# Reordered turn-block matmuls, target one-hots moved wholly to the Scalar engine, and a finer-grained load of the last expert's second weight matrix

A Trainium2 kernel in raw Bass, reviewed for correctness before it was run.

## The reference

~~~python
import numpy as np
import jax
import jax.numpy as jnp
def _softmax(x, axis=-1):
    return jax.nn.softmax(x, axis=axis)
def _gelu(x):
    return jax.nn.gelu(x, approximate=True)
def _silu(x):
    return jax.nn.silu(x)
def _sigmoid(x):
    return jax.nn.sigmoid(x)
def _layernorm(x, axis=-1, eps=1e-05):
    m = jnp.mean(x, axis=axis, keepdims=True)
    v = jnp.var(x, axis=axis, keepdims=True)
    return (x - m) / jnp.sqrt(v + eps)
def _scatter_add(tgt, idx, src, axis=0):
    return tgt.at[idx].add(src)
def _segment_sum(src, seg, n):
    return jax.ops.segment_sum(src, seg, n)
kernel_name = 'mk_gnn_ffn_d2_gnn_r16_1f936d'
def setup_inputs(seed: int=0):
    np.random.seed(seed)
    _w = jnp.asarray
    def _rec_inputs():
        import jax
        import jax.numpy as jnp
        _gk = jax.random.key(seed)
        x = -7.329e-05 + 0.9999 * jax.random.normal(jax.random.fold_in(_gk, 1), (625, 512), jnp.float32)
        src = jax.random.randint(jax.random.fold_in(_gk, 2), (20000,), 0, 625, jnp.int32)
        dst = jax.random.randint(jax.random.fold_in(_gk, 3), (20000,), 0, 625, jnp.int32)
        _o = jnp.argsort(dst, stable=True)
        src = src[_o]
        dst = dst[_o]
        return (x, src, dst)
    x, src, dst = _rec_inputs()
    def _L0_gnn_setup():
        import jax, jax.numpy as jnp
        import numpy as np
        N_NODES = 6250
        N_EDGES = 100000
        IN_CH = 512
        HID_CH = 128
        def _gcn_conv(x, edge_index, W_conv, b_conv):
            N = x.shape[0]
            loop = jnp.arange(N, dtype=edge_index.dtype)
            row = jnp.concatenate([edge_index[0], loop])
            col = jnp.concatenate([edge_index[1], loop])
            ones = jnp.ones(row.shape[0], dtype=x.dtype)
            deg = jax.ops.segment_sum(ones, col, num_segments=N)
            deg_inv_sqrt = jnp.where(deg > 0, jax.lax.rsqrt(deg), 0.0)
            norm = deg_inv_sqrt[row] * deg_inv_sqrt[col]
            h = x @ W_conv
            msg = h[row] * norm[:, None]
            out = jax.ops.segment_sum(msg, col, num_segments=N)
            return out + b_conv
        key = jax.random.key(seed)
        k1, k2, k3, k4, k5, k6 = jax.random.split(key, 6)
        x = jax.random.normal(k1, (N_NODES, IN_CH), dtype=jnp.float32)
        edge_index = jax.random.randint(k2, (2, N_EDGES), 0, N_NODES, dtype=jnp.int64)
        W_conv = jax.random.normal(k3, (IN_CH, HID_CH), dtype=jnp.float32) / np.sqrt(IN_CH)
        b_conv = jnp.zeros((HID_CH,), dtype=jnp.float32)
        W_lin = jax.random.normal(k4, (HID_CH, IN_CH), dtype=jnp.float32) / np.sqrt(HID_CH)
        b_lin = jnp.zeros((IN_CH,), dtype=jnp.float32)
        return {'x': x, 'edge_index': edge_index, 'W_conv': W_conv, 'b_conv': b_conv, 'W_lin': W_lin, 'b_lin': b_lin}
    _L0_gnn_all = _L0_gnn_setup()
    _L0_gnn_in = {k: v for k, v in _L0_gnn_all.items() if k in ('W_conv', 'b_conv', 'W_lin', 'b_lin')}
    del _L0_gnn_all
    def _L0_ffn_setup():
        import jax, jax.numpy as jnp
        import numpy as np
        MARK_AX, OP_ADD, OP_SUB = (0, 1, 2)
        ALU_LO, ALU_HI = (16, 32)
        AX_CARRY_LO, AX_CARRY_HI = (48, 64)
        OPCODE_BASE = 80
        OUTPUT_LO, OUTPUT_HI, CARRY = (128, 144, 160)
        NIB_A, NIB_B, OP_START = (0, 1, 10)
        RESULT, CARRY_OUT = (100, 101)
        GE_POS, GE_DIM = (8, 160)
        OPC_ADD, OPC_SUB = (25, 26)
        B, S, D = (8, 256, 512)
        def _decode_nibble(x, base):
            return jnp.argmax(x[..., base:base + 16] > 0.5, axis=-1).astype(x.dtype)
        def _pipeline(h, W, b):
            for i in range(3):
                h = jnp.einsum('bspd,od->bspo', h, W[i]) + b[i]
                if i < 2:
                    h = jax.nn.relu(h)
            return h
        key = jax.random.key(seed)
        kx, k1, k2, k3, k4 = jax.random.split(key, 5)
        x_bd = jax.random.uniform(kx, (B, S, D), dtype=jnp.float32)
        Wa = jax.random.normal(k1, (3, GE_DIM, GE_DIM), dtype=jnp.float32) * 0.05
        ba = jax.random.normal(k2, (3, GE_DIM), dtype=jnp.float32) * 0.05
        Ws = jax.random.normal(k3, (3, GE_DIM, GE_DIM), dtype=jnp.float32) * 0.05
        bs = jax.random.normal(k4, (3, GE_DIM), dtype=jnp.float32) * 0.05
        return {'x_bd': x_bd, 'Wa': Wa, 'ba': ba, 'Ws': Ws, 'bs': bs}
    _L0_ffn_all = _L0_ffn_setup()
    _L0_ffn_in = {k: v for k, v in _L0_ffn_all.items() if k in ('Wa', 'ba', 'Ws', 'bs')}
    del _L0_ffn_all
    def _L1_gnn_setup():
        import jax, jax.numpy as jnp
        import numpy as np
        N_NODES = 3125
        N_EDGES = 50000
        HIDDEN = 512
        LAYERS = 3
        key = jax.random.key(seed)
        k1, k2, k3 = jax.random.split(key, 3)
        x = jax.random.normal(k1, (N_NODES, HIDDEN), dtype=jnp.float32)
        edge_index = jax.random.randint(k2, (2, N_EDGES), 0, N_NODES, dtype=jnp.int64)
        W = jax.random.normal(k3, (LAYERS, HIDDEN, HIDDEN), dtype=jnp.float32) / np.float32(np.sqrt(HIDDEN))
        b = jnp.zeros((LAYERS, HIDDEN), dtype=jnp.float32)
        return {'x': x, 'edge_index': edge_index, 'W': W, 'b': b}
    _L1_gnn_all = _L1_gnn_setup()
    _L1_gnn_in = {k: v for k, v in _L1_gnn_all.items() if k in ('W', 'b')}
    del _L1_gnn_all
    def _L1_ffn_setup():
        import jax, jax.numpy as jnp
        import numpy as np
        DIM = 512
        DEPTH = 4
        E = 2 ** DEPTH
        HID = 4 * DIM
        B, S = (8, 256)
        def _fff_forward(x, Wr, br, W1, b1, W2, b2):
            Bb, Ss, D = x.shape
            E_ = W1.shape[0]
            depth = int(np.log2(E_))
            xf = x.reshape(-1, D)
            N = xf.shape[0]
            leaf = jnp.zeros((N,), jnp.int32)
            for d in range(depth):
                off = 2 ** d - 1
                cnt = 2 ** d
                logits = xf @ Wr[off:off + cnt].T + br[off:off + cnt]
                sel = jnp.take_along_axis(logits, leaf[:, None], axis=1)[:, 0]
                leaf = leaf * 2 + (sel > 0).astype(jnp.int32)
            onehot = jax.nn.one_hot(leaf, E_, dtype=xf.dtype)
            def body(acc, params):
                w1, bb1, w2, bb2, m = params
                h = jax.nn.gelu(xf @ w1 + bb1, approximate=False)
                y = h @ w2 + bb2
                return (acc + m[:, None] * y, None)
            out, _ = jax.lax.scan(body, jnp.zeros_like(xf), (W1, b1, W2, b2, onehot.T))
            return out.reshape(Bb, Ss, D)
        key = jax.random.key(seed)
        ks = jax.random.split(key, 7)
        sc_in = 1.0 / np.sqrt(DIM)
        sc_hid = 1.0 / np.sqrt(HID)
        return {'x': jax.random.normal(ks[0], (B, S, DIM), jnp.float32), 'Wr': jax.random.normal(ks[1], (E - 1, DIM), jnp.float32) * sc_in, 'br': jax.random.normal(ks[2], (E - 1,), jnp.float32) * 0.01, 'W1': jax.random.normal(ks[3], (E, DIM, HID), jnp.float32) * sc_in, 'b1': jax.random.normal(ks[4], (E, HID), jnp.float32) * 0.01, 'W2': jax.random.normal(ks[5], (E, HID, DIM), jnp.float32) * sc_hid, 'b2': jax.random.normal(ks[6], (E, DIM), jnp.float32) * 0.01}
    _L1_ffn_all = _L1_ffn_setup()
    _L1_ffn_in = {k: v for k, v in _L1_ffn_all.items() if k in ('Wr', 'br', 'W1', 'b1', 'W2', 'b2')}
    del _L1_ffn_all
    return {'x': x, 'src': src, 'dst': dst, 'L0_gnn_W_conv': _L0_gnn_in['W_conv'], 'L0_gnn_b_conv': _L0_gnn_in['b_conv'], 'L0_gnn_W_lin': _L0_gnn_in['W_lin'], 'L0_gnn_b_lin': _L0_gnn_in['b_lin'], 'L0_ffn_Wa': _L0_ffn_in['Wa'], 'L0_ffn_ba': _L0_ffn_in['ba'], 'L0_ffn_Ws': _L0_ffn_in['Ws'], 'L0_ffn_bs': _L0_ffn_in['bs'], 'L1_gnn_W': _L1_gnn_in['W'], 'L1_gnn_b': _L1_gnn_in['b'], 'L1_ffn_Wr': _L1_ffn_in['Wr'], 'L1_ffn_br': _L1_ffn_in['br'], 'L1_ffn_W1': _L1_ffn_in['W1'], 'L1_ffn_b1': _L1_ffn_in['b1'], 'L1_ffn_W2': _L1_ffn_in['W2'], 'L1_ffn_b2': _L1_ffn_in['b2']}
def reference(x, src, dst, L0_gnn_W_conv, L0_gnn_b_conv, L0_gnn_W_lin, L0_gnn_b_lin, L0_ffn_Wa, L0_ffn_ba, L0_ffn_Ws, L0_ffn_bs, L1_gnn_W, L1_gnn_b, L1_ffn_Wr, L1_ffn_br, L1_ffn_W1, L1_ffn_b1, L1_ffn_W2, L1_ffn_b2):
    import jax
    import jax.numpy as jnp
    def _L0_gnn_ref(x, edge_index, W_conv, b_conv, W_lin, b_lin):
        import jax, jax.numpy as jnp
        import numpy as np
        N_NODES = 6250
        N_EDGES = 100000
        IN_CH = 512
        HID_CH = 128
        def _gcn_conv(x, edge_index, W_conv, b_conv):
            N = x.shape[0]
            loop = jnp.arange(N, dtype=edge_index.dtype)
            row = jnp.concatenate([edge_index[0], loop])
            col = jnp.concatenate([edge_index[1], loop])
            ones = jnp.ones(row.shape[0], dtype=x.dtype)
            deg = jax.ops.segment_sum(ones, col, num_segments=N)
            deg_inv_sqrt = jnp.where(deg > 0, jax.lax.rsqrt(deg), 0.0)
            norm = deg_inv_sqrt[row] * deg_inv_sqrt[col]
            h = x @ W_conv
            msg = h[row] * norm[:, None]
            out = jax.ops.segment_sum(msg, col, num_segments=N)
            return out + b_conv
        h = _gcn_conv(x, edge_index, W_conv, b_conv)
        return h @ W_lin + b_lin
    def _L0_ffn_ref(x_bd, Wa, ba, Ws, bs):
        import jax, jax.numpy as jnp
        import numpy as np
        MARK_AX, OP_ADD, OP_SUB = (0, 1, 2)
        ALU_LO, ALU_HI = (16, 32)
        AX_CARRY_LO, AX_CARRY_HI = (48, 64)
        OPCODE_BASE = 80
        OUTPUT_LO, OUTPUT_HI, CARRY = (128, 144, 160)
        NIB_A, NIB_B, OP_START = (0, 1, 10)
        RESULT, CARRY_OUT = (100, 101)
        GE_POS, GE_DIM = (8, 160)
        OPC_ADD, OPC_SUB = (25, 26)
        B, S, D = (8, 256, 512)
        def _decode_nibble(x, base):
            return jnp.argmax(x[..., base:base + 16] > 0.5, axis=-1).astype(x.dtype)
        def _pipeline(h, W, b):
            for i in range(3):
                h = jnp.einsum('bspd,od->bspo', h, W[i]) + b[i]
                if i < 2:
                    h = jax.nn.relu(h)
            return h
        x = x_bd
        Bsz, seq, _ = x.shape
        x_ge = jnp.zeros((Bsz, seq, GE_POS, GE_DIM), dtype=x.dtype)
        x_ge = x_ge.at[..., 0, NIB_A].set(_decode_nibble(x, ALU_LO))
        x_ge = x_ge.at[..., 1, NIB_A].set(_decode_nibble(x, ALU_HI))
        x_ge = x_ge.at[..., 0, NIB_B].set(_decode_nibble(x, AX_CARRY_LO))
        x_ge = x_ge.at[..., 1, NIB_B].set(_decode_nibble(x, AX_CARRY_HI))
        x_ge = x_ge.at[..., :, OP_START + OPC_ADD].set(x[..., OPCODE_BASE + OPC_ADD][..., None])
        x_ge = x_ge.at[..., :, OP_START + OPC_SUB].set(x[..., OPCODE_BASE + OPC_SUB][..., None])
        mark = x[..., MARK_AX] > 0.5
        m_add = mark & (x[..., OP_ADD] > 0.5)
        m_sub = mark & ~(x[..., OP_ADD] > 0.5) & (x[..., OP_SUB] > 0.5)
        active = (m_add | m_sub).astype(x.dtype)
        y_add = _pipeline(x_ge, Wa, ba)
        y_sub = _pipeline(x_ge, Ws, bs)
        y = jnp.where(m_add[..., None, None], y_add, jnp.where(m_sub[..., None, None], y_sub, x_ge))
        res_lo = jnp.clip(jnp.round(y[..., 0, RESULT]), 0, 15).astype(jnp.int32)
        res_hi = jnp.clip(jnp.round(y[..., 1, RESULT]), 0, 15).astype(jnp.int32)
        oh_lo = jax.nn.one_hot(res_lo, 16, dtype=x.dtype) * active[..., None]
        oh_hi = jax.nn.one_hot(res_hi, 16, dtype=x.dtype) * active[..., None]
        carry = (jnp.round(y[..., 1, CARRY_OUT]) > 0.5).astype(x.dtype) * active
        out = x
        out = out.at[..., OUTPUT_LO:OUTPUT_LO + 16].add(2.0 * oh_lo)
        out = out.at[..., OUTPUT_HI:OUTPUT_HI + 16].add(2.0 * oh_hi)
        out = out.at[..., CARRY].add(carry)
        return out
    def _L1_gnn_ref(x, edge_index, W, b):
        import jax, jax.numpy as jnp
        import numpy as np
        N_NODES = 3125
        N_EDGES = 50000
        HIDDEN = 512
        LAYERS = 3
        n = x.shape[0]
        loops = jnp.arange(n, dtype=edge_index.dtype)
        src = jnp.concatenate([edge_index[0], loops])
        dst = jnp.concatenate([edge_index[1], loops])
        deg = jax.ops.segment_sum(jnp.ones_like(dst, dtype=x.dtype), dst, num_segments=n)
        dis = jax.lax.rsqrt(jnp.maximum(deg, 1.0))
        norm = (dis[src] * dis[dst])[:, None]
        for l in range(W.shape[0]):
            h = x @ W[l]
            msg = h[src] * norm
            agg = jax.ops.segment_sum(msg, dst, num_segments=n) + b[l]
            x = jax.nn.relu(agg)
        return x
    def _L1_ffn_ref(x, Wr, br, W1, b1, W2, b2):
        import jax, jax.numpy as jnp
        import numpy as np
        DIM = 512
        DEPTH = 4
        E = 2 ** DEPTH
        HID = 4 * DIM
        B, S = (8, 256)
        def _fff_forward(x, Wr, br, W1, b1, W2, b2):
            Bb, Ss, D = x.shape
            E_ = W1.shape[0]
            depth = int(np.log2(E_))
            xf = x.reshape(-1, D)
            N = xf.shape[0]
            leaf = jnp.zeros((N,), jnp.int32)
            for d in range(depth):
                off = 2 ** d - 1
                cnt = 2 ** d
                logits = xf @ Wr[off:off + cnt].T + br[off:off + cnt]
                sel = jnp.take_along_axis(logits, leaf[:, None], axis=1)[:, 0]
                leaf = leaf * 2 + (sel > 0).astype(jnp.int32)
            onehot = jax.nn.one_hot(leaf, E_, dtype=xf.dtype)
            def body(acc, params):
                w1, bb1, w2, bb2, m = params
                h = jax.nn.gelu(xf @ w1 + bb1, approximate=False)
                y = h @ w2 + bb2
                return (acc + m[:, None] * y, None)
            out, _ = jax.lax.scan(body, jnp.zeros_like(xf), (W1, b1, W2, b2, onehot.T))
            return out.reshape(Bb, Ss, D)
        return _fff_forward(x, Wr, br, W1, b1, W2, b2)
    edge_index = jnp.stack([src, dst])
    x = x + _L0_gnn_ref(_layernorm(x, axis=-1), edge_index, L0_gnn_W_conv, L0_gnn_b_conv, L0_gnn_W_lin, L0_gnn_b_lin)
    x = x + _L0_ffn_ref(_layernorm(x, axis=-1)[None], L0_ffn_Wa, L0_ffn_ba, L0_ffn_Ws, L0_ffn_bs)[0]
    x = x + _L1_gnn_ref(_layernorm(x, axis=-1), edge_index, L1_gnn_W, L1_gnn_b)
    x = x + _L1_ffn_ref(_layernorm(x, axis=-1)[None], L1_ffn_Wr, L1_ffn_br, L1_ffn_W1, L1_ffn_b1, L1_ffn_W2, L1_ffn_b2)[0]
    return x
_drawn_inputs = setup_inputs
def setup_inputs(seed=0):
    import zlib
    import numpy as np
    out = dict(_drawn_inputs(seed))
    spreads = {'L0_gnn_b_conv': (0.0, 0.1), 'L0_gnn_b_lin': (0.0, 0.1), 'L1_gnn_b': (0.0, 0.1)}
    factors = {'L1_ffn_b1': 8.0, 'L1_ffn_b2': 8.0}
    for name, (base, spread) in spreads.items():
        noise = np.random.default_rng([zlib.crc32(name.encode()), seed]).standard_normal(out[name].shape)
        drawn = base * np.exp(spread * noise) if base else spread * noise
        out[name] = jnp.asarray(drawn.astype(out[name].dtype))
    for name, factor in factors.items():
        out[name] = (out[name] * factor).astype(out[name].dtype)
    return out
~~~

## The kernel before

This version failed with a data race:

~~~text
PsumBankConflict: PSUM bank conflict (core 0): Activation READ(P) and the earlier PE WRITE(P) both use PSUM bank 1, partitions 0-31, and nothing orders them: the earlier instruction is PE instruction #447 and engine Activation is only synchronized with PE instructions through #446. Two engines may not access one 2048-byte PSUM bank within the same 32-partition quadrant at the same time, reads included and whether or not their bytes overlap (here partitions 0-124 on PE and 0-124 on Activation): the bank is one single-ported RAM per partition and the hardware does not arbitrate. On trn2 the NEFF runs to completion and NRT reports TRAINIUM_NC_ERROR_TYPE_PSUM_COLLISION (NRT_EXEC_COMPLETED_WITH_ERR, code 1004), a colliding read can return corrupted data and a colliding Activation or DVE write is mostly dropped; measured for every pairing of a PE write, an Activation read or write and a DVE read or write in one block, clean across quadrants and across banks. Order the two with a semaphore wait, or put them on different banks. (neuron-cc's scheduler fences such pairs, in a pass concourse does not run; Tile serializes the accesses to each PSUM bank.)
Prior Instruction I-2191 :  PE Matmult out=[dt.float32@P_set+512:[[4096, 125], [1, 125]]] in=[dt.float32@H_set+2392:[[2560, 126], [1, 125]], dt.float32@FB_set+1128:[[2504, 126], [1, 125]]] start_tensor_calc=True stop_tensor_calc=True tile_size=(128, 128) tile_position=(0, 0) 
[cut]
~~~

Parts that the change does not touch are left out, as marked.

~~~python
from contextlib import ExitStack
import numpy as np
import concourse.bass as bass
from concourse import mybir
F32 = mybir.dt.float32
BF16 = mybir.dt.bfloat16
F16 = mybir.dt.float16
I32 = mybir.dt.int32
U32 = mybir.dt.uint32
ALU = mybir.AluOpType
ACT = mybir.ActivationFunctionType
AX = mybir.AxisListType
N_NODES, DIM, N_EDGES = 625, 512, 20000
NCH = 5
NC = N_NODES // NCH
KD = DIM // 128
HALF = (N_NODES + 1) // 2
NPAD = 2 * HALF
HALVES = ((0, HALF), (HALF, N_NODES))
EPS = 1e-5
RING = 4
GROUP = RING * NC
EG = N_EDGES // GROUP
LAST = NC + 2
SW = NPAD + 2
DW = NC + 1
ACT_D = 3
GE = 160
GM, GT = 128, GE - 128
CASES = 4
NT = CASES + 1
NF = 5
RESULT = 100
FCOLS = 108
CHANGED = 162
NE, HID = 16, 2048
MH = HID // 128
SA, SB_ = 64, 32
ROWS = SA + SB_
FIXED = 4
LARGE = 10
MORE = (N_NODES - 1) // SA
MAX_PAIRS = NE // 2 + -(-MORE // 2)
TAB = 2 * MAX_PAIRS
ROUND = 12582912.0
EMPTY = 8192.0
def build(nc, x, src, dst, Wconv, bconv, Wlin, blin, Wa, ba, Ws, bs, Wg, bg, Wr, br, W1, b1, W2, b2, out):
    ctx = ExitStack()
    with ctx:
        ctx.enter_context(nc.allow_non_contiguous_dma(reason="small bias columns"))
        def sb(name, shape, dt=F32):
            return ctx.enter_context(nc.sbuf_tensor(name, shape, dt))
        def sem(name):
            return ctx.enter_context(nc.semaphore(name))
        w1_sb = [sb(f"w1_{b}", [128, KD, HID]) for b in range(2)]
        w2_sb = [sb(f"w2_{b}", [128, MH, DIM]) for b in range(2)]
        xs = sb("xs", [128, NCH, DIM])
        xn = sb("xn", [128, NCH, DIM])
        XT = sb("XT", [128, 4 * NPAD])
        H = sb("H", [128, NCH * DIM])
        FB = sb("FB", [128, 4 * NPAD])
        C = sb("C", [128, NCH, NPAD])
        G = sb("G", [128, KD * DIM])
        ident = sb("ident", [128, 128])
        ones = sb("ones", [128, 16])
        ones16 = sb("ones16", [128, 128], BF16)
        tri16 = sb("tri16", [128, 128], BF16)
        iota_i = XT[:, 1792:1792 + NPAD].bitcast(I32)
        rev_i = H[:, 1512:1512 + NCH * 64].bitcast(I32)
        part_i = H[:, 1840:1841].bitcast(I32)
        iota = sb("iota", [128, NPAD], F16)
        rev = sb("rev", [128, NCH, 64], F16)
        stats = sb("stats", [128, NCH, 6])
        mv = sb("mv", [128, NCH, 2])
        rstd = sb("rstd", [128, NCH])
        bconv_c = sb("bconv_c", [128, 1])
        bg_c = sb("bg_c", [128, 2, KD])
        bf_c = sb("bf_c", [128, NT])
        b3_c = sb("b3_c", [128, 1])
        br_b = sb("br_b", [128, 15])
        wr_T = sb("wr_T", [128, KD, 32])
        dis_c = sb("dis_c", [128, NCH])
        small = sb("small", [128, 760])
        ranges = sb("ranges", [1, 2, NCH], I32)
# ... lines 85 to 89 left out
        P = ctx.enter_context(nc.psum_tensor("P", [128, 8, 512], F32))
        x_dram = nc.dram_tensor("normed_rows", [N_NODES, DIM], F32, kind="Internal").ap()
        step_i = XT[:, 0:NCH * DW].bitcast(I32)
        step_at = G[:, 640:640 + NCH * DW // 2].bitcast(F16).rearrange("p (t n) -> p t n", t=NCH)
        step16 = G[:, 960:960 + DW // 2].bitcast(BF16)
        unstep = H[:, 2392:2392 + NC]
        disr = [H[0:NC, 1512 + b * DW:1512 + (b + 1) * DW] for b in range(2)]
        S = H[:, 0:RING * SW // 2].bitcast(BF16).rearrange("p (r n) -> p r n", r=RING)
        D = H[:, RING * SW // 2:RING * (SW + DW) // 2].bitcast(BF16).rearrange("p (r n) -> p r n", r=RING)
        assert RING * (SW + DW) // 2 <= 1512
        loops = G[:, 0:NCH * NC].bitcast(BF16)
        ident16 = loops[0:NC, GROUP:GROUP + NC]
# ... lines 102 to 107 left out
        blin_b = H[:, 640:640 + DIM]
        ct = [FB[0:DW, b * 628:b * 628 + GROUP + LAST] for b in range(2)]
        XTn = XT[:, :].rearrange("p (k n) -> p k n", k=KD)
        Hn = H[:, :].rearrange("p (c n) -> p c n", c=NCH)
# ... lines 112 to 178 left out
        s_w2_two = sem("w2_in_tile2_quarter")
        s_w1_two, s_w2_end, s_w1q = sem("w1_in_tiles2_5"), sem("w2_in_end"), sem("tile0_w1_block_used")
        s_w2 = [[sem(f"w2_in{b}_{h}") for h in range(2)] for b in range(2)]
        s_iota, s_ident, s_rev, s_ones, s_loops, s_winz = (sem(n) for n in
# ... lines 183 to 220 left out
        ALL_CHUNKS = ((0, NCH),)
        LAST_CHUNKS = ((0, 3), (3, 4), (4, 5))
# ... lines 223 to 226 left out
        def _(sp):
# ... lines 228 to 265 left out
            for b in range(2):
# ... lines 267 to 269 left out
                for h in range(2):
                    sp.dma_start(w2_sb[b][:, 8 * h:8 * h + 8, :],
                                 W2[b, h * HID // 2:(h + 1) * HID // 2, :].rearrange("(p m) n -> p m n", p=128)).then_inc(s_w2[b][h], 16)
            sp.wait_ge(s_blk, NCH)
# ... lines 274 to 299 left out
            sp.wait_ge(s_ga, 4 * KD + NCH)
            sp.dma_start(b1_nat, b1.rearrange("e (h n) -> (e h) n", h=2)).then_inc(s_b1, 16)
            first_of_two(1)
            sp.wait_ge(s_ost, 16 * 2 * NCH)
            first_of_two(2)
            sp.wait_ge(s_lgT, 2)
            sp.dma_start(w2_two, W2[2, 0:HID // 2, :].rearrange("(p m) n -> p m n", p=128)[:, 0:4, :]).then_inc(s_w2_two, 16)
            sp.wait_ge(s_xst, 16 * 2 * NCH)
            sp.wait_ge(s_xrow, 1)
            first_of_two(3)
            for k in range(KD):
                if k < KD - 1:
                    sp.wait_ge(s_w1q, k + 1)
                else:
                    sp.wait_ge(s_h, 2)
                sp.dma_start(w1_sb[0][:, k, :], w1_block(3, k)).then_inc(s_w1[0][k // 2], 16)
            sp.wait_ge(s_table, 1)
            load_end = sp.value_load(npairs_t[0:1, 1:2], min_val=NE // 2 - 2, max_val=MAX_PAIRS - 2)
            def expert(i):
                return sp.value_load(tab[0:1, bass.ds(i, 1)], min_val=0, max_val=NE - 1)
            e = expert(4)
            for k in range(KD):
                j, r = k // 2, k % 2
                if k < KD - 1:
                    sp.wait_ge(s_w1q, KD - 1 + k + 1)
                else:
                    sp.wait_ge(s_h, 4)
                sp.dma_start(w1_sb[1][:, k, :], W1[bass.ds(e, 1), j * 256:(j + 1) * 256, :].rearrange("a (p r) n -> p (a r) n", r=2)[:, r, :]).then_inc(s_w1[1][j], 16)
            for q in range(1, 4):
                h, r = q // 2, q % 2
                sp.wait_ge(s_l2, q + 1)
                sp.dma_start(w2_sb[0][:, 4 * q:4 * q + 4, :],
                             W2[2, h * HID // 2:(h + 1) * HID // 2, :].rearrange("(p m) n -> p m n", p=128)[:, 4 * r:4 * r + 4, :]).then_inc(s_w2[0][h], 16)
            def half_used(j, user):
                if j == 0:
                    sp.wait_ge(s_w1u, user)
                else:
                    sp.wait_ge(s_h, 2 * user + 2)
            def load_w1(i, b, user):
                e = expert(i)
                for j in range(2):
                    half_used(j, user)
                    sp.dma_start(w1_sb[b][:, 2 * j:2 * j + 2, :],
                                 W1[bass.ds(e, 1), j * 256:(j + 1) * 256, :].rearrange("a (p r) n -> p (a r) n", r=2)).then_inc(s_w1[b][j], 16)
            def load_w1_five():
                e = expert(5)
                for k in range(KD):
                    j, r = k // 2, k % 2
                    half_used(j, 2)
                    sp.dma_start(w1_two[k], W1[bass.ds(e, 1), j * 256:(j + 1) * 256, :].rearrange("a (p r) n -> p (a r) n", r=2)[:, r, :]).then_inc(s_w1_two, 16)
            def load_w2(i, b, end=False):
                e = expert(i)
                for h in range(2):
                    w = W2[bass.ds(e, 1), h * HID // 2:(h + 1) * HID // 2, :].rearrange("a (p m) n -> p (a m) n", p=128)
                    sp.wait_ge(s_l2, 4 * (i - 2) + 2 * h + 2)
                    if end and h == 1:
                        sp.dma_start(w2_sb[b][:, 8:12, :], w[:, 0:4, :]).then_inc(s_w2[b][1], 16)
                        sp.dma_start(w2_sb[b][:, 12:16, :], w[:, 4:8, :]).then_inc(s_w2_end, 16)
                    else:
                        sp.dma_start(w2_sb[b][:, 8 * h:8 * h + 8, :], w).then_inc(s_w2[b][h], 16)
            load_w2(3, 1)
            load_w1_five()
            load_w2(4, 0)
            load_w1(6, 0, user=3)
            load_w2(5, 1)
            load_w1(7, 1, user=4)
            load_w2(6, 0)
            load_w2(7, 1)
            with sp.Fori(3, load_end) as p:
                for b in range(2):
                    load_w1(2 * p + b + 2, b, user=2 * p + b)
                    load_w2(2 * p + b + 2, b)
            for b in range(2):
                load_w1(2 * load_end + b + 2, b, user=2 * load_end + b)
                load_w2(2 * load_end + b + 2, b, end=(b == 1))
        @block.gpsimd
        def _(pool):
            n = [0]
            def link(ins):
                n[0] += 1
                ins.then_inc(s_pool, 1)
                pool.wait_ge(s_pool, n[0])
            nc.gpsimd.iota(iota_i[:, :], pattern=[[1, NPAD]], base=0, channel_multiplier=0).then_inc(s_iota, 1)
            nc.gpsimd.iota(part_i, pattern=[[0, 1]], base=0, channel_multiplier=1)
            nc.gpsimd.iota(rev_i, pattern=[[0, NCH * 4], [-1, 16]], base=16, channel_multiplier=0).then_inc(s_rev, 1)
            nc.gpsimd.memset(wnat[:, 4, :], 0.0)
            nc.gpsimd.memset(b3_c[:, :], 0.0)
            nc.gpsimd.memset(w3_T, 0.0).then_inc(s_wz, 1)
            nc.gpsimd.memset(wr_T[:, :, :], 0.0).then_inc(s_wrz, 1)
            link(nc.gpsimd.memset(ident[:, :], 0.0))
            nc.gpsimd.affine_select(out=ident[:, :], in_=ident[:, :], compare_op=ALU.not_equal, fill=1.0, base=0,
                                    pattern=[[-1, 128]], channel_multiplier=1).then_inc(s_ident, 1)
            nc.gpsimd.iota(step_i, pattern=[[2 * NC, NCH], [2, DW]], base=-1, channel_multiplier=0).then_inc(s_stepi, 1)
            nc.gpsimd.memset(ones[:, :], 1.0).then_inc(s_ones, 1)
            link(nc.gpsimd.memset(ones16[:, :], 1.0))
            nc.gpsimd.affine_select(out=tri16[:, :], in_=ones16[:, :], compare_op=ALU.is_gt, fill=0.0, base=0,
                                    pattern=[[1, 128]], channel_multiplier=-1).then_inc(s_ones, 1)
            nc.gpsimd.memset(S[:, :, NPAD:SW], 1.0).then_inc(s_ones, 1)
            link(nc.gpsimd.memset(loops[:, :], 0.0))
            nc.gpsimd.affine_select(out=ident16, in_=ident16, compare_op=ALU.not_equal, fill=1.0, base=0,
                                    pattern=[[-1, NC]], channel_multiplier=1)
            link(nc.gpsimd.memset(step16, 2.0))
            nc.gpsimd.affine_select(out=step16, in_=step16, compare_op=ALU.is_ge, fill=0.0, base=0,
                                    pattern=[[-1, DW]], channel_multiplier=1).then_inc(s_loops, 1)
            link(nc.gpsimd.memset(unstep, 0.0))
            link(nc.gpsimd.affine_select(out=unstep, in_=unstep, compare_op=ALU.not_equal, fill=0.5, base=0,
                                         pattern=[[-1, NC]], channel_multiplier=1))
            nc.gpsimd.affine_select(out=unstep, in_=unstep, compare_op=ALU.not_equal, fill=-0.5, base=-1,
                                    pattern=[[-1, NC]], channel_multiplier=1).then_inc(s_unstep, 1)
            nc.gpsimd.memset(G[:, 1024:1024 + 4 * GE], 0.0).then_inc(s_winz, 1)
            pool.wait_ge(s_turned, NCH)
            nc.gpsimd.memset(feat, 0.0).then_inc(s_fz, 1)
            pool.wait_ge(s_ahead, 1)
            pool.wait_ge(s_feat, 1)
            for c in range(NCH):
# ... lines 415 to 431 left out
            def scatter(p, b, count):
                i = 2 * p + b
                if not (isinstance(p, int) and p == 0):
                    hold(s_yst[b], 16 * p)
                pool.sem_inc(s_yfree, 1)
# ... lines 437 to 457 left out
            def move_rows(p, b):
# ... lines 459 to 461 left out
                scatter(p, b, 2 * i + 4)
                if isinstance(p, int) and i == LARGE:
                    pool.wait_ge(s_ycpB, 1)
                    nc.gpsimd.indirect_dma_start(out=out.rearrange("t (g n) -> (t g) n", g=4),
# ... lines 466 to 483 left out
        def _(act):
            batch_no = [0]
            def sqrt_var(batches=ALL_CHUNKS):
                for first, end in batches:
                    batch_no[0] += 1
                    act.wait_ge(s_var, batch_no[0])
                    nc.scalar.activation(rstd[0:NC, first:end], rstd[0:NC, first:end], ACT.Sqrt).then_inc(s_std, 1)
            tp_no = [0]
            def copy_chunk(c, bank):
# ... lines 493 to 514 left out
            def target_onehots(t, of):
                lo_g, length = of
                with act.Fori(0, length) as u:
                    for j in range(ACT_D):
                        act.wait_ge(s_used[t], u * RING + j + 1)
                        nc.scalar.activation(D[0:NC, j, :], step_at[0:NC, t, :], ACT.Sign, bias=ef[0:NC, 1, j, bass.ds(lo_g + u, 1)],
                                             scale=-1.0).then_inc(s_dhot[t], 1)
            def root_degree(t):
                act.wait_ge(s_deg, t + 1)
                if t >= 2:
                    act.wait_ge(s_A, t - 1)
                nc.scalar.activation(disr[t % 2], P[0:NC, 2 * (t % 3) + 1, 128:128 + DW], ACT.Sqrt, bias=ones[0:NC, 0:1]).then_inc(s_sq, 1)
            of = groups(0)
            target_onehots(0, of)
            of = groups(1)
            def copy_block(t):
                b0 = 2 * (t % 3)
                act.wait_ge(s_blk, t + 1)
                if t >= 2:
                    act.wait_ge(s_turned, t - 1)
                nc.scalar.activation(ct[t % 2][:, 0:GROUP], P[0:DW, b0, 0:GROUP], ACT.Copy)
                nc.scalar.activation(ct[t % 2][:, GROUP:GROUP + LAST], P[0:DW, b0 + 1, 0:LAST], ACT.Copy).then_inc(s_ct, 1)
            copy_block(0)
            act.wait_ge(s_wmid, 1)
# ... lines 539 to 608 left out
            def tile_out(p, b):
                i = 2 * p + b
                more = isinstance(p, int) and i == LARGE
                act.wait_ge(s_bTc, i + 1)
                for rd in range(2):
# ... lines 614 to 635 left out
            last = act.value_load(npairs_t[0:1, 0:1], min_val=NE // 2 - 1, max_val=MAX_PAIRS - 1)
            for b in range(2):
                tile_out(LARGE // 2, b)
            with act.Fori(LARGE // 2 + 1, last) as p:
                for b in range(2):
                    tile_out(p, b)
            for b in range(2):
                tile_out(last, b)
        @block.tensor
        def _(pe):
            def keep_warm(n, data, bank=7, width=DIM):
                for _ in range(n):
                    nc.tensor.matmul(P[:, bank, 0:width], ident[0:NC, :], data, start=True, stop=True)
            pe.wait_ge(s_ident, 1)
            pe.wait_ge(s_mm, 1)
            for i in range(2):
                mm = nc.tensor.matmul(P[0:1, 7, i * EG:(i + 1) * EG], stats[0:EG, 0, i:i + 1], ident[0:EG, 0:EG], start=True, stop=True)
            mm.then_inc(s_mmrow, 1)
            pe.wait_ge(s_er, 1)
            for i in range(2):
                for j in range(RING):
                    at = (i * RING + j) * EG
                    t = nc.tensor.transpose(P[0:NC, 6, at:at + EG], er[:, i, j * NC:(j + 1) * NC], ident[0:EG, 0:EG])
            t.then_inc(s_ecol, 1)
            four = ident[0:NC, :].unsqueeze(1).to_broadcast([NC, 4, 128])
            pe.wait_ge(s_ones, 3)
            for _ in range(4):
                nc.tensor.matmul(P[:, 5, :], ones16[:, :], tri16[:, :].unsqueeze(1).to_broadcast([128, 4, 128]), start=True, stop=True)
            pe.wait_ge(s_ones, 3)
            pe.wait_ge(s_loops, 1)
            pe.wait_ge(s_range, 1)
            def count_block(t):
                b0 = 2 * (t % 3)
                if t >= 3:
                    pe.wait_ge(s_A, t - 2)
                length = pe.value_load(ranges[0:1, 1, t:t + 1], min_val=1, max_val=EG)
                w = GROUP - t * NC
                nc.tensor.matmul(P[0:DW, b0, 0:4 * NC], step16[0:NC, :], loops[0:NC, w:w + 4 * NC], start=True, stop=False, skip_group_check=True)
                nc.tensor.matmul(P[0:DW, b0 + 1, 0:LAST], step16[0:NC, :], loops[0:NC, w + 4 * NC:w + 4 * NC + LAST],
                                 start=True, stop=False, skip_group_check=True)
                with pe.Fori(0, length) as u:
                    for j in range(RING):
                        pe.wait_ge(s_onehot[t], u * RING + j + 1)
                        if j < ACT_D:
                            pe.wait_ge(s_dhot[t], u * ACT_D + j + 1)
                        nc.tensor.matmul(P[0:DW, b0, 0:GROUP], D[0:NC, j, :], S[0:NC, j, 0:GROUP], start=False, stop=False, skip_group_check=True)
                        nc.tensor.matmul(P[0:DW, b0 + 1, 0:LAST], D[0:NC, j, :], S[0:NC, j, GROUP:GROUP + LAST],
                                         start=False, stop=False, skip_group_check=True).then_inc(s_used[t], 1)
                for i in range(2):
                    mm = nc.tensor.matmul(P[0:DW, b0 + i, 0:2], step16[0:NC, :], loops[0:NC, 0:2], start=False, stop=True, skip_group_check=True)
                    if i == 0 and t < NCH - 1:
                        mm.then_inc(s_used[t + 1], RING)
                mm.then_inc(s_blk, 1)
            def turn_block(t):
                b0 = 2 * (t % 3)
                pe.wait_ge(s_ct, t + 1)
                pe.wait_ge(s_unstep, 1)
                deg = ct[t % 2][:, GROUP + LAST - 1:GROUP + LAST]
                nc.tensor.matmul(P[0:NC, b0 + 1, 128:128 + NC], deg.to_broadcast([DW, NC]), unstep[0:DW, :], start=True, stop=True)
                nc.tensor.matmul(P[0:NC, b0 + 1, 128 + NC:128 + DW], unstep[0:DW, :], deg, start=True, stop=True).then_inc(s_deg, 1)
                nc.tensor.matmul(P[0:NC, b0 + 1, 0:NC], ct[t % 2][:, 4 * NC:5 * NC], unstep[0:DW, :], start=True, stop=True)
                for m in range(4):
                    tr = nc.tensor.matmul(P[0:NC, b0, m * NC:(m + 1) * NC], ct[t % 2][:, m * NC:(m + 1) * NC], unstep[0:DW, :], start=True, stop=True)
                tr.then_inc(s_turned, 1)
            def transpose_chunk(c, bank):
                for k in range(KD):
                    t = nc.tensor.transpose(P[:, bank, k * NC:(k + 1) * NC], xn[0:NC, c, k * 128:(k + 1) * 128], ident[0:NC, 0:NC])
                t.then_inc(s_tp, 1)
            def conv_chunk(c, bank, at):
                pe.wait_ge(s_tpc, c + 1)
                for k in range(KD):
                    mm = nc.tensor.matmul(P[0:NC, bank, at:at + 128], XTn[:, k, c * NC:(c + 1) * NC],
                                          wconv[:, k, :], start=(k == 0), stop=(k == KD - 1))
                if c >= 2:
                    mm.then_inc(s_h0, 1)
            count_block(0)
            pe.wait_ge(s_ffnw, n_ffnw[0])
            pe.wait_ge(s_range, 1)
            for k in range(5):
                bank, at = (6, k * 128) if k < 4 else (7, 128)
                nc.tensor.transpose(P[:, bank, at:at + 128], wnat[:, k, :], ident[:, :])
            for k in range(KD):
                t = nc.tensor.transpose(P[:, 7, k * 15:(k + 1) * 15], wr_nat[:, k * 128:(k + 1) * 128], ident[0:15, 0:15])
            t.then_inc(s_wmid, 1)
            turn_block(0)
            pe.wait_ge(s_wmidc, 3)
            for c, bank in ((0, 4), (1, 5), (2, 6)):
                pe.wait_ge(s_ln, c + 1)
                transpose_chunk(c, bank)
            pe.wait_ge(s_wconv, 16)
            conv_chunk(0, 7, 0)
            count_block(1)
            conv_chunk(1, 7, 128)
            count_block(2)
            turn_block(1)
            conv_chunk(2, 7, 256)
            pe.wait_ge(s_ln, NCH)
            count_block(3)
            turn_block(2)
            transpose_chunk(3, 6)
            count_block(4)
            turn_block(3)
            turn_block(4)
            pe.wait_ge(s_tpc, 4)
            transpose_chunk(4, 6)
            pe.wait_ge(s_A, 3)
            conv_chunk(3, 4, 0)
            conv_chunk(4, 5, 0)
            ln_no = [1]
            def transpose_norm(bank=0):
                ln_no[0] += 1
                for c in range(NCH):
                    pe.wait_ge(s_ln, (ln_no[0] - 1) * NCH + c + 1)
                    transpose_chunk(c, bank + c)
            pe.wait_ge(s_A, NCH)
            for i, (a, b) in enumerate(HALVES):
                for c in range(NCH):
                    if i == 0:
# ... lines 754 to 821 left out
            def gnn_h(l, first=False):
                pe.wait_ge(s_gw, 16 * (l + 1))
                for c in range(NCH):
                    if first:
                        pe.wait_ge(s_tpc, NCH + c + 1)
                    for k in range(KD):
                        if not first and c == 0 and k in (0, KD - 1):
                            pe.wait_ge(s_gac, l * (2 * KD) - (2 if k == 0 else 0))
                        mm = nc.tensor.matmul(P[0:NC, c, :], XTn[:, k, c * NC:(c + 1) * NC], Gw[:, k, :], start=(k == 0), stop=(k == KD - 1))
# ... lines 831 to 916 left out
            def first_layer(p, b):
                i = 2 * p + b
                more = isinstance(p, int) and i == LARGE
                early = isinstance(p, int) and i < 2
                pe.wait_ge(s_xTc, i + 1)
                static = isinstance(p, int) and p < 3
                own = not (static and i in (2, 5))
                buffer = (0, 1, None, 0, 1, None)[i] if static else b
                blocks = [w1_sb[buffer][:, k, :] for k in range(KD)] if own else w1_two
# ... lines 926 to 933 left out
                def first_a(h, k):
# ... lines 935 to 937 left out
                    if k == KD - 1:
                        mm.then_inc(s_h, 1)
                    elif h == 1 and early:
                        mm.then_inc(s_w1q, 1)
                    elif early and i == 1 and h == 0 and k == 2:
                        mm.then_inc(s_w1u, 1)
                    elif h == 1 and k == 1 and not more:
                        mm.then_inc(s_w1u, 1)
                def first_b(k):
# ... lines 947 to 955 left out
                for j in range(2):
                    first_ready(j)
                    ks = (2 * j, 2 * j + 1)
                    if early:
                        for k in ks:
                            for h in range(2):
                                first_a(h, k)
                        continue
                    for k in ks:
                        first_a(0, k)
                    if more and j == 1:
                        for k in ks:
                            first_b(k)
                    for k in ks:
                        first_a(1, k)
                    if more and j == 0:
                        for k in ks:
                            first_b(k)
            def tile(p, b, end=False):
                i = 2 * p + b
                more = isinstance(p, int) and i == LARGE
                first = isinstance(p, int) and i == 0
                second = isinstance(p, int) and i == 1
                def turn(to, h):
                    for j in range(4):
                        t = nc.tensor.transpose(P[:, to, j * 128:(j + 1) * 128], h_sb[:, h, j * 128:(j + 1) * 128], ident[:, :])
                    return t
                if not second:
                    first_layer(p, b)
                if first:
                    pe.wait_ge(s_xr, 16)
                    turn_rows(1)
                pe.wait_ge(s_hc, 2 * i + 1)
                turn(3, 0).then_inc(s_hT, 1)
                pe.wait_ge(s_bTc, i + 1)
                pe.wait_ge(s_ycp, i + 1)
                for g in range(2):
                    nc.tensor.matmul(P[g * SA:(g + 1) * SA, 7, 0:256], bT[b][:, MH:MH + 1].to_broadcast([128, SA]),
                                     b2_rows[:, g * 256:(g + 1) * 256], start=True, stop=False)
                if not (first or second or end):
                    pe.wait_ge(s_xr, 16 * i + 16)
                    turn_rows(i + 1)
                pe.wait_ge(s_hc, 2 * i + 2)
                turn(4, 1).then_inc(s_hT, 1)
                if first:
                    first_layer(0, 1)
                    slot_tokens()
                def second_a(q):
                    apart = isinstance(p, int) and i == 2
                    if apart and q == 0:
                        pe.wait_ge(s_w2_two, 16)
                    elif q % 2 == 0 or (apart and q == 1):
                        if b or first or q < 2:
                            pe.wait_ge(s_w2[b][q // 2], 16 * (p + 1))
                        else:
                            pe.wait_ge(s_w2[0][1], 16 * (p + 2))
                    elif end and q == 3:
                        pe.wait_ge(s_w2_end, 16)
                    pe.wait_ge(s_gelu, 4 * i + q + 1)
                    for m in range(4 * q, 4 * q + 4):
                        for g in range(2):
                            w2 = w2_two[:, m] if apart and q == 0 else w2_sb[b][:, m]
                            mm = nc.tensor.matmul(P[g * SA:(g + 1) * SA, 7, 0:256], hT[:, m, :], w2[:, g * 256:(g + 1) * 256],
                                                  start=False, stop=(m == MH - 1))
                    if not more:
                        mm.then_inc(s_l2, 1)
                def second_b(q):
                    pe.wait_ge(s_geluB, q + 1)
                    if q == 0:
                        for g in range(4):
                            nc.tensor.matmul(P[g * SB_:(g + 1) * SB_, 5, 0:128], bT[b][:, MH:MH + 1].to_broadcast([128, SB_]),
                                             b2_rows[:, g * 128:(g + 1) * 128], start=True, stop=False)
                    for m in range(4 * q, 4 * q + 4):
                        for g in range(4):
                            mm = nc.tensor.matmul(P[g * SB_:(g + 1) * SB_, 5, 0:128], hTB[:, m, :], w2_sb[b][:, m, g * 128:(g + 1) * 128],
                                                  start=False, stop=(m == MH - 1))
                    mm.then_inc(s_l2, 1)
                second_a(0)
                if more:
                    pe.wait_ge(s_hBc, 1)
                    turn(0, 2).then_inc(s_hTB, 1)
                    second_a(1)
                    second_a(2)
                    second_b(0)
                    second_b(1)
                    second_a(3)
                    second_b(2)
                    second_b(3)
                    return
                for q in range(1, 4):
                    if second and q == 3:
                        pe.wait_ge(s_xr, 32)
                        turn_rows(2)
                    second_a(q)
            for p in range(3):
                for b in range(2):
                    tile(p, b)
            pe.wait_ge(s_table, 1)
            last = pe.value_load(npairs_t[0:1, 0:1], min_val=NE // 2 - 1, max_val=MAX_PAIRS - 1)
            with pe.Fori(3, LARGE // 2) as p:
                for b in range(2):
                    tile(p, b)
            pe.wait_ge(s_xrB, 16)
            for r in range(2):
                t = nc.tensor.transpose(P[:, 2, r * 2 * SB_:(r + 1) * 2 * SB_], x_rowB.rearrange("p (n r) -> p r n", r=2)[:, r, :],
                                        ident[0:2 * SB_, 0:2 * SB_])
            t.then_inc(s_xTB, 1)
            for b in range(2):
                tile(LARGE // 2, b)
            with pe.Fori(LARGE // 2 + 1, last) as p:
                for b in range(2):
                    tile(p, b)
            for b in range(2):
                tile(last, b, end=(b == 1))
        @block.vector
        def _(dve):
            n = [0]
            def link(ins):
# ... lines 1074 to 1110 left out
            def onehots(t, of):
                lo_g, length = of
                with dve.Fori(0, length) as u:
                    for j in range(RING):
                        dve.wait_ge(s_used[t], u * RING + j + 1)
                        hot = ts(S[0:NC, j, 0:NPAD], iota[0:NC, :], ef[0:NC, 0, j, bass.ds(lo_g + u, 1)], None, ALU.is_equal)
                        if j >= ACT_D:
                            hot = ts(D[0:NC, j, :], step_at[0:NC, t, :], ef[0:NC, 1, j, bass.ds(lo_g + u, 1)], 2.0, ALU.is_lt, ALU.mult)
                        hot.then_inc(s_onehot[t], 1)
            def into_c(t):
                b0, cols = 2 * (t % 3), slice(t * NC, (t + 1) * NC)
                dve.wait_ge(s_sq, t + 1)
                link(nc.vector.reciprocal(disr[t % 2], disr[t % 2]))
                nc.vector.tensor_copy(dis_c[0:NC, t:t + 1], disr[t % 2][:, NC:DW])
                dve.wait_ge(s_turned, t + 1)
                tt(C[0:NC, 0:4, cols], P[0:NC, b0, 0:4 * NC].rearrange("p (m n) -> p m n", m=4),
                   disr[t % 2][:, 0:NC].unsqueeze(1).to_broadcast([NC, 4, NC]), ALU.mult)
                tt(C[0:NC, 4, cols], P[0:NC, b0 + 1, 0:NC], disr[t % 2][:, 0:NC], ALU.mult).then_inc(s_A, 1)
            batch_no = [0]
            def norm(chunk_ready=None, batches=ALL_CHUNKS, ahead=0, halves=False):
                for first, end in batches:
                    for c in range(first, end):
                        if chunk_ready:
                            chunk_ready(c)
                        last = nc.vector.bn_stats(stats2[0:NC, c, 0, :] if halves else stats[0:NC, c, :], xs[0:NC, c, 0:CHANGED if halves else DIM])
                    link(last)
                    for c in range(first, end):
                        last = nc.vector.bn_aggr(mv[0:NC, c, :], stats2[0:NC, c].rearrange("p s v -> p (s v)") if halves else stats[0:NC, c, :])
                    link(last)
                    ts(rstd[0:NC, first:end], mv[0:NC, first:end, 1], EPS, None, ALU.add).then_inc(s_var, 1)
                    batch_no[0] += 1
                    dve.wait_ge(s_std, batch_no[0])
                    link(nc.vector.reciprocal(rstd[0:NC, first:end], rstd[0:NC, first:end]))
                    if ahead:
                        for c in range(first, end):
                            last = ts(xn[0:NC, c, 0:ahead], xs[0:NC, c, 0:ahead], mv[0:NC, c, 0:1], rstd[0:NC, c:c + 1], ALU.subtract, ALU.mult)
                        link(last)
                        dve.sem_inc(s_ahead, 1)
                        continue
                    for c in range(first, end):
                        ts(xn[0:NC, c, :], xs[0:NC, c, :], mv[0:NC, c, 0:1], rstd[0:NC, c:c + 1], ALU.subtract, ALU.mult).then_inc(s_ln, 1)
            of = groups(0)
# ... lines 1153 to 1336 left out
            def number_rows():
# ... lines 1338 to 1353 left out
                for which, per, of in ((0, 2.0, half_of), (1, 4.0, quarter_of), (2, 2.0, half_ofB)):
# ... lines 1355 to 1358 left out
                    ts(rows_i[0:rows, which, :], rows_f[0:rows, which, :], of[0:rows, :], None, ALU.add).then_inc(s_idx, 1)
            def tile_copies(p, b, end=False):
                i = 2 * p + b
                if isinstance(p, int) and i == 0:
                    number_rows()
                    return
                e = dve.value_load(tab[0:1, bass.ds(i, 1)], min_val=0, max_val=NE - 1)
                for t in range(2):
                    dve.wait_ge(s_h, 2 * i + t + 1)
                    nc.vector.tensor_copy(h_sb[:, t, :].rearrange("p (r n) -> p r n", r=4), P[:, t, :].rearrange("p (n r) -> p r n", r=4)).then_inc(s_hc, 1)
                    if t == 0:
                        nc.vector.tensor_copy(bT[b], b1T_flat[:, bass.ds(e * (MH + 1), MH + 1)]).then_inc(s_bTc, 1)
                if isinstance(p, int) and i == LARGE:
                    dve.wait_ge(s_hB, 1)
                    nc.vector.tensor_copy(h_sb[:, 2, :].rearrange("p (r n) -> p r n", r=4), P[:, 2, :].rearrange("p (n r) -> p r n", r=4)).then_inc(s_hBc, 1)
                if not end:
                    copy_inputs(i + 1, 1 - b)
            for b in range(2):
# ... lines 1377 to 1388 left out
            for b in range(2):
                tile_copies(last, b, end=(b == 1))
_INS = ["x", "src", "dst", "L0_gnn_W_conv", "L0_gnn_b_conv", "L0_gnn_W_lin", "L0_gnn_b_lin", "L0_ffn_Wa", "L0_ffn_ba",
        "L0_ffn_Ws", "L0_ffn_bs", "L1_gnn_W", "L1_gnn_b", "L1_ffn_Wr", "L1_ffn_br", "L1_ffn_W1", "L1_ffn_b1",
        "L1_ffn_W2", "L1_ffn_b2"]
def kernel(**inputs):
# ... lines 1395 to 1400 left out
    for name in _INS:
        a = _np.ascontiguousarray(inputs[name])
        arrays[f"in_{name}"] = a
        args.append(nc.dram_tensor(f"in_{name}", a.shape, _mybir.dt.from_np(a.dtype), kind="ExternalInput").ap())
    args.append(nc.dram_tensor("out_0", (N_NODES, DIM), _mybir.dt.float32, kind="ExternalOutput").ap())
# ... lines 1406 to 1409 left out
~~~

## The change

The change clears the PSUM bank conflict between the degree read and the block-turning matmuls by issuing every matmul into the odd bank before the degree semaphore is raised. It gives all four ring slots of the target step encoding to the Scalar engine (`ACT_D = 4`), so that the Vector engine builds only the source one-hots. It also cuts the last quarter of the final tile's W2 load into two DMAs, so that PE can start on rows 12 and 13 while rows 14 and 15 still arrive.

~~~diff
--- before.py
+++ after.py
@@ -23,9 +23,9 @@
 EG = N_EDGES // GROUP
 LAST = NC + 2
 SW = NPAD + 2
 DW = NC + 1
-ACT_D = 3
+ACT_D = 4
 GE = 160
 GM, GT = 128, GE - 128
 CASES = 4
 NT = CASES + 1
@@ -353,9 +353,10 @@
                     w = W2[bass.ds(e, 1), h * HID // 2:(h + 1) * HID // 2, :].rearrange("a (p m) n -> p (a m) n", p=128)
                     sp.wait_ge(s_l2, 4 * (i - 2) + 2 * h + 2)
                     if end and h == 1:
                         sp.dma_start(w2_sb[b][:, 8:12, :], w[:, 0:4, :]).then_inc(s_w2[b][1], 16)
-                        sp.dma_start(w2_sb[b][:, 12:16, :], w[:, 4:8, :]).then_inc(s_w2_end, 16)
+                        for m in (4, 6):
+                            sp.dma_start(w2_sb[b][:, 8 + m:10 + m, :], w[:, m:m + 2, :]).then_inc(s_w2_end, 16)
                     else:
                         sp.dma_start(w2_sb[b][:, 8 * h:8 * h + 8, :], w).then_inc(s_w2[b][h], 16)
             load_w2(3, 1)
             load_w1_five()
@@ -689,12 +690,12 @@
             def turn_block(t):
                 b0 = 2 * (t % 3)
                 pe.wait_ge(s_ct, t + 1)
                 pe.wait_ge(s_unstep, 1)
+                nc.tensor.matmul(P[0:NC, b0 + 1, 0:NC], ct[t % 2][:, 4 * NC:5 * NC], unstep[0:DW, :], start=True, stop=True)
                 deg = ct[t % 2][:, GROUP + LAST - 1:GROUP + LAST]
                 nc.tensor.matmul(P[0:NC, b0 + 1, 128:128 + NC], deg.to_broadcast([DW, NC]), unstep[0:DW, :], start=True, stop=True)
                 nc.tensor.matmul(P[0:NC, b0 + 1, 128 + NC:128 + DW], unstep[0:DW, :], deg, start=True, stop=True).then_inc(s_deg, 1)
-                nc.tensor.matmul(P[0:NC, b0 + 1, 0:NC], ct[t % 2][:, 4 * NC:5 * NC], unstep[0:DW, :], start=True, stop=True)
                 for m in range(4):
                     tr = nc.tensor.matmul(P[0:NC, b0, m * NC:(m + 1) * NC], ct[t % 2][:, m * NC:(m + 1) * NC], unstep[0:DW, :], start=True, stop=True)
                 tr.then_inc(s_turned, 1)
             def transpose_chunk(c, bank):
@@ -1012,8 +1013,10 @@
                     elif end and q == 3:
                         pe.wait_ge(s_w2_end, 16)
                     pe.wait_ge(s_gelu, 4 * i + q + 1)
                     for m in range(4 * q, 4 * q + 4):
+                        if end and m == 14:
+                            pe.wait_ge(s_w2_end, 32)
                         for g in range(2):
                             w2 = w2_two[:, m] if apart and q == 0 else w2_sb[b][:, m]
                             mm = nc.tensor.matmul(P[g * SA:(g + 1) * SA, 7, 0:256], hT[:, m, :], w2[:, g * 256:(g + 1) * 256],
                                                   start=False, stop=(m == MH - 1))
~~~

## The check

The check is the build for the chip, then a run in the instruction-level simulator with its race detector on. The run must end, and the outputs must be finite and agree with the reference within bounds. The ways it can end:

A. it passes
B. a data race: two accesses to the same memory (SBUF, PSUM or DRAM) that nothing orders, a PSUM bank conflict among them
C. a semaphore race: a wait that different increments can meet, or an increment or clear that is not ordered with a wait and can change what the wait sees
D. deadlock or hang: instructions wait on each other for ever, whether the build finds the cycle, the simulator stops, or the run times out
E. NaN or inf turns up in an output or on the way
F. wrong values: finite, but they differ from the reference by more than the check allows
G. a read of memory that was never written or still holds another tile's data, or an access out of bounds
H. the build refuses the kernel: no space, an operand or instruction that the hardware rules do not allow, or a check of the builder such as low-precision accumulation
I. the chip stops the program with an error

## The review, before the run

**PSUM in `turn_block`.** The reported pair was PE writing `P[0:NC, b0 + 1, 0:NC]` in bank 1 (t = 3) against `root_degree` reading the same bank after `s_deg`. That matmul now comes before the one carrying `.then_inc(s_deg, 1)`. PE's remaining four matmuls write only bank `b0`, while Activation reads `b0 + 1`.
- DVE reads the odd bank after `dve.wait_ge(s_sq, t + 1)`, so Activation has finished with it.
- The next count into the bank waits `s_A >= t - 2`, which follows `s_sq`.
- Each of these matmuls is complete in itself with `start=True`. It clears flags and not data, so the new order loses no values.
- The moved matmul still follows the waits on `s_ct` and `s_unstep`. Safe.

**`ACT_D = 4`, values.** The DVE form gave 0/2 and Sign gives -1/+1. They differ by a constant along the step axis, and `unstep` (0.5, -0.5) cancels it. `step_at` is half of the odd `step_i`, which is below 2048, so it is exact in fp16. The old DVE form compared the same `ef` entry against `step_at`. Taking `ef` as the target (its fill is not shown), Sign never sees zero.

**`ACT_D = 4`, counts.**
- Activation raises `s_dhot[t]` four times a trip, and PE waits `u * ACT_D + j + 1`.
- DVE still raises `s_onehot[t]` once per j, now on the S write.
- Slot 3 is reused after `s_used[t] >= 4u + 4`. The starting credit of 4 plus 4u uses makes that exactly the previous trip's use of slot 3.
- Activation already took part in every trip, so no new wait cycle appears.
- Slot 3 of D occupies H columns 1445 to 1508. An earlier tenant of those columns that only DVE ordered is possible in the omitted lines, but slots 0 to 2 were already Activation's.

**W2 load, WAR and shapes.** Both pieces follow `sp.wait_ge(s_l2, 4 * (i - 2) + 2 * h + 2)`, so tile i-2 has finished with the half. The slices 12:14 and 14:16 match `w[:, 4:6]` and `w[:, 6:8]`. The total is 32 and the last wait is 32, so nothing hangs.

**W2 load, completion: least trust.** Two DMAs are issued back to back in `for m in (4, 6):`, both with `.then_inc(s_w2_end, 16)`. SP waits for nothing between them. PE then does `pe.wait_ge(s_w2_end, 16)` and reads `w2_sb[b][:, 12]` and `[:, 13]`.

A DMA's 16 is the sum of increments from up to 16 engines that finish independently. The Trainium skill's page "DMA: Bandwidth & Descriptors" states that completion is not FIFO per issuing engine. It adds that two in-flight DMAs sharing one semaphore can satisfy a partial threshold before the first has landed.

With numbers: ten engines finished with both pieces give 20, which passes 16 while six engines' share of rows 12 and 13 is missing. The second DMA alone could also supply the 16. Only the wait for 32 is unambiguous, and it comes after m = 12 and 13 have been read.

Nothing else orders the first piece. `s_w2[b][1]` covers rows 8 to 11, and `s_gelu` concerns `hT`.

The rest of the file avoids this pattern. Tile 2's quarters 2 and 3 share `s_w2[0][1]`, but PE waits for both together with `16 * (p + 2)`. The quarter needed early has its own `s_w2_two`, and `s_w2_end` itself was separate from `s_w2[b][1]`. Before the change, `s_w2_end` had a single producer.

The simulator may well deliver the data in order, so values would look right. The race detector should object that either increment can meet the wait for 16. It could instead report the matmul's read against the first DMA's write, or accept same-queue order. Giving the second piece its own semaphore would repair it.

Chances: A 19%, B 10%, C 62%, D 2%, E 1%, F 2%, G 1%, H 2%, I 1%.

Forecast: C

## The result

The version failed with a semaphore race.

~~~text
SemaphoreRace: PE (I-4012) waits for semaphore $116 w2_in_end >= 16, which can be met by SP (I-667) (incremented it to 16) and also by SP (I-672) (incremented it to 32): on hardware the wait may pass after either.
~~~

## The repair

A later version passed the same check. Against the failing version:

~~~diff
--- before.py
+++ after.py
@@ -171,19 +171,19 @@
                 v = v.rearrange(f"p ({names}) -> p {names}", **{f"d{i}": d for i, d in enumerate(dims)})
             return v
         leaf = sv(150, NCH, NE)
         keys = sv(716, NCH)
         oh16 = small[:, 230:230 + NCH * NE // 2].bitcast(BF16).rearrange("p (c e) -> p c e", e=NE)
         s_edges, s_x, s_wconv, s_blin, s_cols = (sem(n) for n in ("edges_in", "x_in", "wconv_in", "blin_in", "cols_in"))
         s_wlin, s_ffnw, s_win, s_gw, s_bg2 = (sem(n) for n in ("wlin_in", "ffnw_in", "win_in", "gnnw_in", "bg2_in"))
         s_w1 = [[sem(f"w1_in{b}_{j}") for j in range(2)] for b in range(2)]
         s_w2_two = sem("w2_in_tile2_quarter")
-        s_w1_two, s_w2_end, s_w1q = sem("w1_in_tiles2_5"), sem("w2_in_end"), sem("tile0_w1_block_used")
+        s_w1_two, s_w2_end, s_w1q = sem("w1_in_tiles2_5"), [sem(f"w2_in_end{k}") for k in range(2)], sem("tile0_w1_block_used")
         s_w2 = [[sem(f"w2_in{b}_{h}") for h in range(2)] for b in range(2)]
         s_iota, s_ident, s_rev, s_ones, s_loops, s_winz = (sem(n) for n in
             ("iota_ready", "ident_ready", "rev_ready", "ones_ready", "loops_ready", "win_cleared"))
         s_pool = sem("pool_chain")
         s_wz = sem("ffn_weights_cleared")
         s_dve = sem("dve_chain")
         s_var, s_std, s_ln = sem("var_ready"), sem("std_ready"), sem("layernorm_ready")
         s_tp, s_tpc = sem("transposed"), sem("transposed_copied")
         s_h0, s_h0c = sem("h0_ready"), sem("h0_copied")
@@ -348,20 +348,20 @@
                     half_used(j, 2)
                     sp.dma_start(w1_two[k], W1[bass.ds(e, 1), j * 256:(j + 1) * 256, :].rearrange("a (p r) n -> p (a r) n", r=2)[:, r, :]).then_inc(s_w1_two, 16)
             def load_w2(i, b, end=False):
                 e = expert(i)
                 for h in range(2):
                     w = W2[bass.ds(e, 1), h * HID // 2:(h + 1) * HID // 2, :].rearrange("a (p m) n -> p (a m) n", p=128)
                     sp.wait_ge(s_l2, 4 * (i - 2) + 2 * h + 2)
                     if end and h == 1:
                         sp.dma_start(w2_sb[b][:, 8:12, :], w[:, 0:4, :]).then_inc(s_w2[b][1], 16)
-                        for m in (4, 6):
-                            sp.dma_start(w2_sb[b][:, 8 + m:10 + m, :], w[:, m:m + 2, :]).then_inc(s_w2_end, 16)
+                        for k in range(2):
+                            sp.dma_start(w2_sb[b][:, 12 + 2 * k:14 + 2 * k, :], w[:, 4 + 2 * k:6 + 2 * k, :]).then_inc(s_w2_end[k], 16)
                     else:
                         sp.dma_start(w2_sb[b][:, 8 * h:8 * h + 8, :], w).then_inc(s_w2[b][h], 16)
             load_w2(3, 1)
             load_w1_five()
             load_w2(4, 0)
             load_w1(6, 0, user=3)
             load_w2(5, 1)
             load_w1(7, 1, user=4)
             load_w2(6, 0)
@@ -1005,23 +1005,23 @@
                     apart = isinstance(p, int) and i == 2
                     if apart and q == 0:
                         pe.wait_ge(s_w2_two, 16)
                     elif q % 2 == 0 or (apart and q == 1):
                         if b or first or q < 2:
                             pe.wait_ge(s_w2[b][q // 2], 16 * (p + 1))
                         else:
                             pe.wait_ge(s_w2[0][1], 16 * (p + 2))
                     elif end and q == 3:
-                        pe.wait_ge(s_w2_end, 16)
+                        pe.wait_ge(s_w2_end[0], 16)
                     pe.wait_ge(s_gelu, 4 * i + q + 1)
                     for m in range(4 * q, 4 * q + 4):
                         if end and m == 14:
-                            pe.wait_ge(s_w2_end, 32)
+                            pe.wait_ge(s_w2_end[1], 16)
                         for g in range(2):
                             w2 = w2_two[:, m] if apart and q == 0 else w2_sb[b][:, m]
                             mm = nc.tensor.matmul(P[g * SA:(g + 1) * SA, 7, 0:256], hT[:, m, :], w2[:, g * 256:(g + 1) * 256],
                                                   start=False, stop=(m == MH - 1))
                     if not more:
                         mm.then_inc(s_l2, 1)
                 def second_b(q):
                     pe.wait_ge(s_geluB, q + 1)
                     if q == 0:
~~~

## Why

**The lines.** For the last tile, `load_w2` issues two DMAs on one semaphore:

`for m in (4, 6):`
`sp.dma_start(w2_sb[b][:, 8 + m:10 + m, :], w[:, m:m + 2, :]).then_inc(s_w2_end, 16)`

SP waits for nothing between them, so both can be in flight together. PE waits twice on that semaphore. At `end and q == 3` it does `pe.wait_ge(s_w2_end, 16)` and multiplies with rows 12 and 13. At `m == 14` it does `pe.wait_ge(s_w2_end, 32)` and goes on to rows 14 and 15.

**The arithmetic.** The loop runs once in the kernel, in the final `load_w2(..., end=(b == 1))`, so `s_w2_end` ends at 32. The wait for 32 needs both increments and is unambiguous. The wait for 16 needs only half of the total, and nothing says which half.

Each DMA adds its 16 in parts as its engines finish. A value of 16 can be the whole first DMA, the whole second, or a mixture. A mixture does not mean that rows 12 and 13 have landed.

The tool states this: the wait "can be met by SP (I-667) (incremented it to 16) and also by SP (I-672) (incremented it to 32)". The two SP instructions are the two DMAs of the loop, and I-4012 is the PE wait for 16.

No other wait covers rows 12 and 13. `s_w2[b][1]` is raised by the DMA into `w2_sb[b][:, 8:12, :]`, and `s_gelu` is not raised by these loads.

**The repair.** Three places belong together:
- `s_w2_end` becomes a list of two semaphores, `[sem(f"w2_in_end{k}") for k in range(2)]`.
- The DMA for piece k does `.then_inc(s_w2_end[k], 16)`.
- PE waits `s_w2_end[0] >= 16` before m = 12 and `s_w2_end[1] >= 16` before m = 14.

Each semaphore then has one producer and reaches exactly the value waited for. This is a cure and not a silencing, because a full count of 16 on a semaphore of its own means that this DMA's data has landed. The finer overlap is kept.

The rewritten slices move the same bytes: `12 + 2 * k:14 + 2 * k` is 12:14 and 14:16, as `8 + m:10 + m` was. The change from `m` to `k` only supplies the index.

**What has nothing to do with it.** The reordered matmul in `turn_block` and `ACT_D = 4` are both untouched by the repair, and the repaired version passed. The new matmul order therefore does remove the earlier bank conflict, and the Scalar engine's fourth one-hot slot is sound under this check.

**What is not settled.** The failing run's output values are not shown, so whether the simulator ever delivered stale rows is unknown. Waiting for 32 before m = 12 would also remove the ambiguity, at the cost of the overlap that the split was for (not run).

## On a chip

It can do harm on a chip: PE may multiply with rows 12 and 13 of `w2_sb[b]` while part of them still holds the older weights of that buffer, which would give finite wrong values for the last tile's rows. This rests on the Trainium skill's page "DMA: Bandwidth & Descriptors", which reports stale partitions on trn2 when two in-flight DMAs shared one semaphore. How often this kernel would hit the window is not shown.

## The review in hindsight

The forecast was right, and the cause, the wait and the repair were all named. The deciding step was to ask what a count of 16 proves when two DMAs feed it: "ten engines finished with both pieces give 20, which passes 16". The check that no other wait covers rows 12 and 13 then closed the way out.

Clearing the other two edits by their waits and counts also helped, for the repaired version keeps both and passes.

One sentence claims more than the printed lines allow: "The rest of the file avoids this pattern". The review backed it for `s_w2`, `s_w2_two` and the old `s_w2_end`. But `s_w1[0][k // 2]` takes two DMAs for tile 3's blocks and `s_w1_two` takes four for tile 5's, and the body of `first_ready`, where their waits would be expected, is left out. The later version passed with those SP lines unchanged, so the claim did no damage, but it was not checked.

## What to carry to other kernels

When one DMA is split into pieces so that a consumer can start early, give each piece that is waited for separately its own semaphore. A wait for 16 on a semaphore that two in-flight DMAs both raise does not say which data has landed; no wait below the full total does. For every such semaphore, list the DMAs that can be in flight together and compare each wait with the count before them plus the sum of their increments.
